# A change to a kernel

A Trainium2 kernel in Tile. Each change is traced through the code before it is run; then its result is given, and at the end why.

## The inputs

From the reference program:

~~~python
kernel_name = 'mk_adj_resnorm_d1_adj_512_9267eb'
def setup_inputs(seed: int = 0):
    np.random.seed(seed)
    _w = jnp.asarray
    def _rec_inputs():
        import jax
        import jax.numpy as jnp
        _gk = jax.random.key(seed)
        x = -0.0002928 + 1 * jax.random.normal(jax.random.fold_in(_gk, 1), (16, 1024, 512), jnp.float32)
        _w = (1.0 + jnp.arange(1024, dtype=jnp.float32)) ** -0.5
        _w = _w / _w.mean()
        _pij = jnp.clip(0.00390625 * _w[:, None] * _w[None, :], 0.0, 1.0)
        _a = jax.random.uniform(jax.random.fold_in(_gk, 2), (1024, 1024)) < _pij
        _af = _a.astype(jnp.float32)
        adj = _af
        return x, adj
    x, adj = _rec_inputs()
    def _L0_gnn_setup():
        import jax, jax.numpy as jnp
        import numpy as np
        B, N, D, H = (4, 2048, 512, 8)
        HD = D // H
        key = jax.random.key(seed)
        ks = jax.random.split(key, 10)
        x = jax.random.normal(ks[0], (B, N, D), dtype=jnp.float32)
        adj = (jax.random.uniform(ks[1], (N, N)) < 0.1).astype(jnp.float32)
        s = 1.0 / np.sqrt(D)
        Wq = jax.random.normal(ks[2], (D, D), dtype=jnp.float32) * s
        Wk = jax.random.normal(ks[3], (D, D), dtype=jnp.float32) * s
        Wv = jax.random.normal(ks[4], (D, D), dtype=jnp.float32) * s
        Wo = jax.random.normal(ks[5], (D, D), dtype=jnp.float32) * s
        bq = jnp.zeros((D,), jnp.float32)
        bk = jnp.zeros((D,), jnp.float32)
        bv = jnp.zeros((D,), jnp.float32)
        bo = jnp.zeros((D,), jnp.float32)
        return {'x': x, 'adj': adj, 'Wq': Wq, 'bq': bq, 'Wk': Wk, 'bk': bk, 'Wv': Wv, 'bv': bv, 'Wo': Wo, 'bo': bo}
    _L0_gnn_all = _L0_gnn_setup()
    _L0_gnn_in = {k: v for k, v in _L0_gnn_all.items() if k in ('Wq', 'bq', 'Wk', 'bk', 'Wv', 'bv', 'Wo', 'bo', )}
    del _L0_gnn_all
    return {
        "x": x,
        "adj": adj,
        "L0_gnn_Wq": _L0_gnn_in["Wq"],
        "L0_gnn_bq": _L0_gnn_in["bq"],
        "L0_gnn_Wk": _L0_gnn_in["Wk"],
        "L0_gnn_bk": _L0_gnn_in["bk"],
        "L0_gnn_Wv": _L0_gnn_in["Wv"],
        "L0_gnn_bv": _L0_gnn_in["bv"],
        "L0_gnn_Wo": _L0_gnn_in["Wo"],
        "L0_gnn_bo": _L0_gnn_in["bo"],
    }
~~~

## The kernel

This version passes the check below. Parts that the changes do not touch are left out, as marked.

~~~python
from contextlib import ExitStack
import concourse.bass as bass
import concourse.tile as tile
from concourse import mybir
from concourse.bass import ds, ts
from concourse.bass_types import dram_disjoint_views
from concourse.masks import make_identity
from concourse._compat import with_exitstack
F32 = mybir.dt.float32
BF16 = mybir.dt.bfloat16
I32 = mybir.dt.int32
AF = mybir.ActivationFunctionType
# ... lines 13 to 18 left out
RANGE = 1e-25, 1e25
OWN = (2, 1, 2, 3, 4, 5, 5, 7)
BLOCKS = (0, 0, 0, 0, 0, 0, 1, 5)
DEGREE = (8, 8, 8, 8, 8, 8, 16, 80)
AHEAD = 8
KG_BUFS, Q_BUFS, QT_BUFS, PV_BUFS, Y_BUFS = 8, 5, 3, 5, 6
NO_ROW = 65536.0
LONE, ONE_KEY, ONE_KEY_AT, ONE_KEY_LAST = 64, 1, (7, 4), (3, 0)
PAIRED_FROM, SPARED = 2, 56
LONE_TILE, MORE_TILE, MORE_AT = 8, 9, (5, 0)
CUT = 0.0158
LAZY = 2
SPILL = (*(8 * b + t for b in range(4, 12) for t in (3, 6)), 45, 69, 93, 102, 103, 106, 107)
STORED = {*SPILL, *(i for i in range(10, 102) if i % 8 in (2, 4, 5, 7)), *(i for i in range(102, 128) if i % 8 > 1)}
LATE = 12
AHEAD_LAST = 11
ROWS = 3
EARLY = 13
FIRST = 11
LEAD_IN = 39
FRONT_BY = -14
SEGMENT = 64
TOP = 8
ADJ_AT = {-36: (0,), -35: (1, 2), -34: (3, 4), -33: (5,), -32: (6, 7)}
CHECKS_AT = -27
BIAS_AT = -8
MORE_RANKS_AT = 1
NORMS_AT = 18
LOOK_FROM = -17
REST_FROM = {7: -24, 6: -6}
PRODUCT = 0.86
SUM = 0.87
TRANSPOSE = 0.44
LEAD_SHARE = 3.3
# ... lines 53 to 58 stand in the diff
    B, N, D = x.shape
    HD = D // HEADS
    NPAIR = D // P
    NT = N // P
    HALF = N // 2
    scale = 1.0 / HD ** 0.5
    with tc.tile_pool(name="gwork", bufs=1) as work, tc.tile_pool(name="gsmall", bufs=2) as small, \
            tc.tile_pool(name="gpsum", bufs=1, space=bass.MemoryType.PSUM) as psum:
        W = dict(W)
        for name, w in (("k", wk), ("v", wv)):
            W[name] = work.tile([P, NPAIR, D], F32, name=f"g_w{name}")
            nc.sync.dma_start(W[name], w.rearrange("(c p) e -> p c e", p=P))
        neg_half = work.tile([P, 1], F32, name="g_neg_half")
        nc.gpsimd.memset(neg_half, -0.5)
        with tc.For_i(0, B, 1) as b:
            xs = work.tile([P, NT, D], F32, name="g_x")
            nc.sync.dma_start(xs, x[ds(b, 1), :, :].rearrange("o (t p) d -> p (o t) d", p=P))
            xT = work.tile([P, NPAIR, N], F32, name="g_xT")
            for c in range(NPAIR):
                p = psum.tile([P, 2, HALF], F32, tag="g_big", name=f"g_pxT_{c}", bufs=3)
                for t in range(NT):
                    nc.tensor.transpose(p[:, t // 4, ts(t % 4, P)], xs[:, t, ts(c, P)], ident)
                nc.vector.tensor_copy(xT[:, c, :], p.rearrange("p a n -> p (a n)"))
            v = work.tile([P, NT, D], F32, name="g_v")
            for t in range(NT):
                p = psum.tile([P, 2, HALF], F32, tag="g_big", name=f"g_pv_{t}", bufs=3)
                for c in range(NPAIR):
                    nc.tensor.matmul(p[:, 0, :], xT[:, c, ts(t, P)], W["v"][:, c, :], start=(c == 0), stop=(c == NPAIR - 1))
                nc.scalar.copy(v[:, t, :], p[:, 0, :])
            oT = work.tile([P, NPAIR, N], F32, name="g_oT")
            for hp in range(NPAIR):
                qk = []
                for i, name in enumerate("qk"):
                    p = psum.tile([P, 2, HALF], F32, tag="g_big", name=f"g_p{name}_{hp}", bufs=3)
                    for c in range(NPAIR):
                        for n in range(2):
                            nc.tensor.matmul(
                                p[:, n, :], W[name][:, c, ts(hp, P)], xT[:, c, ts(n, HALF)],
# ... lines 97 to 104 left out
                    qk.append(s)
# ... lines 106 to 137 left out
            for t in range(NT):
                p = psum.tile([P, 2, HALF], F32, tag="g_big", name=f"g_po_{t}", bufs=3)
                for c in range(NPAIR):
                    nc.tensor.matmul(p[:, 0, :], oT[:, c, ts(t, P)], W["o"][:, c, :], start=(c == 0), stop=(c == NPAIR - 1))
# ... lines 142 to 168 left out
):
    nc = tc.nc
    B, N, D = x.shape
    HD = D // HEADS
    NPAIR = D // P
# ... lines 174 to 178 left out
    NS = sum(BLOCKS)
    NB = NS + sum(OWN)
    first = [sum(BLOCKS[:t]) for t in range(NT)]
# ... lines 182 to 185 left out
    for t in range(len(SHORT), NT):
        own.append(own[-1] + (OWN[t - 1] if t > len(SHORT) else SHORT_KEYS))
    NK = own[-1] + OWN[-1]
    NBT = NB - OWN[ONE_KEY]
    assert OWN[ONE_KEY] == 1 and BLOCKS[ONE_KEY] == 0
    const = ctx.enter_context(tc.tile_pool(name="const", bufs=1))
    ident = const.tile([P, P], F32, name="ident")
    make_identity(nc, ident)
    W = {}
    for name in "qo":
        W[name] = const.tile([P, NPAIR, D], F32, name=f"w{name}")
# ... lines 197 to 203 left out
    with ExitStack() as main:
        one = main.enter_context(tc.tile_pool(name="one", bufs=1))
        work = main.enter_context(tc.tile_pool(name="work", bufs=1))
        small = main.enter_context(tc.tile_pool(name="small", bufs=4))
        psum = main.enter_context(tc.tile_pool(name="psum", bufs=1, space=bass.MemoryType.PSUM))
        dram = main.enter_context(tc.tile_pool(name="dram", bufs=1, space=bass.MemoryType.DRAM))
        def fill_psum(name):
            return psum.tile([P, HALF], F32, tag="fill", name=name, bufs=4)
# ... lines 212 to 224 left out
        before = one.tile([P, P], F32, name="before")
# ... lines 226 to 229 left out
        B11, B21, B22, T1, T2, T3, T4 = (
# ... lines 231 to 258 left out
        ADJ = []
# ... lines 260 to 288 left out
        def loads():
            load_w(W["q"], wq)
# ... lines 291 to 295 left out
            load_w(B21, wk[HD2:D, :])
# ... lines 297 to 300 left out
            load_w(W["o"], wo)
# ... lines 302 to 304 left out
            for i in range(1, ROWS):
                nc.scalar.dma_start(q_rows[i][ds(ONE_KEY * P, P), :], zeros[:, 0:D])
# ... lines 307 to 314 left out
            combined.append(True)
            yield
            nc.vector.tensor_tensor(T3, B22, B12[0], op=OP.subtract)
            nc.vector.tensor_tensor(T4, B21, T2, op=OP.subtract)
# ... lines 319 to 323 left out
        def bias_setup():
# ... lines 325 to 337 left out
            for c in range(NPAIR):
                nc.tensor.matmul(pb, bvb[:, c, :], W["o"][:, c, :], start=(c == 0), stop=(c == NPAIR - 1))
# ... lines 340 to 367 left out
        now, plan, rest, urgent, known, waiting, combined = [0], {}, {}, [], [], [], []
        def later(k, fn):
            plan.setdefault(now[0] + k, []).append(fn)
        def later_last(k, fn):
            rest.setdefault(now[0] + k, []).append(fn)
        def most(t, scratch, copied):
            nc.vector.tensor_tensor(scratch, ADJ[t], place, op=OP.mult)
            nc.vector.max(out=asked[:, t, 2:], in_=scratch)
            nc.scalar.activation(copied, ADJ[t], AF.Copy, accum_out=asked[:, t, 1:2])
        def ranks():
            yield
            for t in range(NT):
                ADJ.append(work.tile([P, N], F32, tag="kvg", name=f"adj_{t}", bufs=KG_BUFS))
# ... lines 381 to 384 left out
            while now[0] <= max(ADJ_AT):
                for t in ADJ_AT.get(now[0], ()):
# ... lines 387 to 419 left out
            nc.sync.dma_start(ranked[:, ONE_KEY, :], order[LONE:LONE + P, :])
# ... lines 421 to 423 left out
            known.append(True)
# ... lines 425 to 436 left out
            for tiles, K in ((slice(0, short), SHORT_KEYS), *((slice(t, t + 1), OWN[t]) for t in range(short, NT))):
                n = tiles.stop - tiles.start
                rows, at = ranked[:, tiles, 2:2 + K], own[tiles.start]
                missing = absent[:, at:at + n * K].rearrange("p (t k) -> p t k", t=n)
                nc.vector.tensor_scalar(missing, rows, 0.0, None, op0=OP.is_lt)
                nc.vector.scalar_tensor_tensor(
                    key_row[:, NS + at:NS + at + n * K].rearrange("p (t k) -> p t k", t=n), missing, NO_ROW, rows,
# ... lines 444 to 451 left out
        def more_ranks():
            A, M, L, X = range(4)
            for col, at, lo, hi in ((A, 0, SPARED, SPARED + P), (M, 0, LONE + P, 2 * P), (M, LONE, LONE + P, 2 * P), (L, 0, 0, SPARED), (L, SPARED, 0, SPARED)):
                nc.sync.dma_start(others[at:at + hi - lo, col, :], order[lo:hi, :])
# ... lines 456 to 487 left out
            at = NS + NK
            nc.vector.tensor_copy(key_row[:, at:at + 1], others[:, A, 2:3])
            nc.vector.tensor_copy(key_row[:, at + 3:at + 4], others[:, X, 2:3])
            missing, rows = absent[:, NK:NK + 2], others[:, M, 2:4]
            nc.vector.tensor_scalar(missing, rows, 0.0, None, op0=OP.is_lt)
            nc.vector.scalar_tensor_tensor(key_row[:, at + 1:at + 3], missing, NO_ROW, rows, op0=OP.mult, op1=OP.max)
            nc.vector.tensor_scalar(missing, missing, -NEG, None, op0=OP.mult)
            yield
            for h in range(HEADS):
                sq = work.tile([P, D], F32, tag="ysq", name=f"sq_wq_{h}", bufs=1)[:, 0:NPAIR * HD].rearrange("p (c d) -> p c d", c=NPAIR)
                nc.scalar.activation(sq, W["q"][:, :, ts(h, HD)], AF.Square, accum_out=wq_norm[:, h:h + 1])
                if h % 2:
                    yield
        def lookups():
            at = NS + NK
            groups = [[NS + own[t] + i for i in range(OWN[t])] for t in range(NT)]
            groups += [[first[t] + i for i in range(BLOCKS[t])] for t in range(len(SHORT), NT)]
            groups.append(list(range(at, at + 4)))
            for i, group in enumerate(groups):
# ... lines 507 to 515 left out
                def copy(lo=lo, hi=hi):
                    if lo == at:
                        nc.vector.scalar_tensor_tensor(
                            found_place[:, at + 1:at + 3], shifts[0].to_broadcast([P, 2]), N + 1.0, found_place[:, at + 1:at + 3],
                            op0=OP.mult, op1=OP.add,
                        )
                        nc.vector.scalar_tensor_tensor(
                            found_place[:, at + 3:], shifts[1], N + 1.0, found_place[:, at + 3:], op0=OP.mult, op1=OP.add
                        )
                    nc.vector.tensor_copy(place_row[:, lo:hi], found_place[:, lo:hi])
                    looked.append(lo)
                later(3, copy)
# ... lines 528 to 535 left out
        def edges(t):
# ... lines 537 to 593 left out
                yield
            step = min(nb, HALF // (J + 3))
            assert step * J <= D
            for i0 in range(0, nb, step):
                n = min(step, nb - i0)
                g0 = first[t] + i0
                pg = fill_psum(f"pe_{t}_{i0}")
                g = pg[:, 0:n * (J + 3)].rearrange("p (n j) -> p n j", n=n)
                for i in range(n):
                    nc.tensor.matmul(g[:, i, :], of[:, ts(i0 + i, P)], kl, start=True, stop=True)
                yield
                e = small.tile([P, 2, n], F32, tag=f"ee{n}", name=f"ee_{t}_{i0}", bufs=1)
                m = work.tile([P, D], F32, tag="qk", name=f"em_{t}_{i0}", bufs=2)[:, 0:n * J].rearrange("p (n j) -> p n j", n=n)
                nc.vector.tensor_tensor(e[:, 0, :], placed[:, i0:i0 + n], g[:, :, J], op=OP.subtract)
                nc.vector.tensor_tensor(
                    m, place[:, None, 0:J].to_broadcast([P, n, J]), e[:, 0, :, None].to_broadcast([P, n, J]),
                    op=OP.is_equal,
                )
                nc.vector.tensor_tensor(m, g[:, :, 0:J], m, op=OP.mult)
                nc.vector.tensor_reduce(e[:, 1, :], m, axis=AX.X, op=OP.add)
                nc.vector.tensor_scalar(e[:, 1, :], e[:, 1, :], -1.0, None, op0=OP.add)
                nc.vector.tensor_scalar(e[:, 0, :], e[:, 1, :], 0.0, NO_ROW, op0=OP.is_lt, op1=OP.mult)
                nc.vector.tensor_tensor(key_row[:, g0:g0 + n], e[:, 1, :], e[:, 0, :], op=OP.max)
                nc.vector.tensor_copy(query_row[:, g0:g0 + n], g[:, :, J + 2])
                nc.vector.tensor_copy(query_row0[:, g0:g0 + n], g[:, :, J + 1])
            for i0 in range(0, nb, 4):
                n = min(4, nb - i0)
                pt = fill_psum(f"pof_{t}_{i0}")
                for i in range(n):
                    nc.tensor.transpose(pt[:, ts(i, P)], of[:, ts(i0 + i, P)], ident)
                yield
                nc.scalar.copy(
                    sums[:, first[t] + i0:first[t] + i0 + n, :], pt[:, 0:n * P].rearrange("p (n q) -> p n q", n=n)
# ... lines 627 to 632 stand in the diff
            if b < B:
                if b and not known:
                    waiting.append((b, t))
                    return
                X[b, t] = work.tile([P, D], F32, tag="x", name=f"x_{b}_{t}", bufs=3)
                if b:
                    gather_x(X[b, t], b, t)
                else:
                    nc.sync.dma_start(X[b, t], x[b, ds(t * P, P), :])
        def transpose_x(b, t):
            def pe():
                xs = X.pop((b, t))
                p = fill_psum(f"pxT_{b}_{t}")
                for c in range(NPAIR):
                    nc.tensor.transpose(p[:, ts(c, P)], xs[:, ts(c, P)], ident)
                def out():
                    XT[b, t] = work.tile([P, D], F32, tag="xT", name=f"xT_{b}_{t}", bufs=4)
                    nc.scalar.copy(XT[b, t], p)
                    n = b * NT + t + 3
                    if t == 0 and b >= PAIRED_FROM:
                        if not merged(b):
                            BOTH[b // 2] = work.tile([P, 2, NPAIR, P], F32, tag="place", name=f"both_{b}", bufs=1)
                        nc.scalar.copy(
                            BOTH[b // 2].rearrange("p w c (h n) -> p h c w n", h=2)[:, b % 2],
                            p.rearrange("p (c w n) -> p c w n", c=NPAIR, w=2),
                        )
                        sq = work.tile([P, D], F32, tag="ysq", name=f"sq_x_{b}", bufs=1)
                        nc.scalar.activation(sq[0:LONE, :], xs[0:LONE, :], AF.Square, accum_out=x_norm[0:LONE, b:b + 1])
                    if b * NT + t in STORED:
                        nc.sync.dma_start(residual[b * NT + t], xs)
                        later(2, lambda: load_x(n // NT, n % NT))
                    else:
                        load_x(n // NT, n % NT)
# ... lines 666 to 671 stand in the diff
                    nc.vector.tensor_tensor(s[2], x0[:, 0:HD2], x1[:, 0:HD2], op=OP.subtract)
                    nc.vector.tensor_tensor(s[1], s[0], x0[:, 0:HD2], op=OP.subtract)
                    nc.vector.tensor_tensor(s[3], x0[:, HD2:D], s[1], op=OP.subtract)
# ... lines 675 to 681 stand in the diff
                p = PS[name]
                nc.tensor.matmul(p, lhs(c), w[:, c, :], start=(c == 0), stop=(c == NPAIR - 1))
# ... lines 684 to 690 stand in the diff
                nc.scalar.activation(sq, s[:, ts(h, P)], AF.Square, scale=scale, accum_out=sums[:, h:h + 1])
        def norm(b, t, k):
            if b not in NRM:
                NRM[b] = work.tile([P, NT, NPAIR], F32, tag="nrm", name=f"nrm_{b}", bufs=2)
            squares(f"k_{b}_{t}", k, NRM[b][:, t, :])
        def pair(b, j):
            tt = 2 * j, 2 * j + 1
            R = {}
            def new_kv(i):
                KV[b, tt[i]] = work.tile([P, 2 * D], F32, tag="kv", name=f"kv_{b}_{tt[i]}", bufs=5)
                return KV[b, tt[i]]
            def out_q(i, p):
                assert gathered[0] >= start[max(0, b - ROWS + 1)]
                tag, bufs = ("q", 2) if b or j else ("y", Y_BUFS)
                q = work.tile([P, D], F32, tag=tag, name=f"q_{b}_{tt[i]}", bufs=bufs)
                nc.vector.scalar_tensor_tensor(q, p, scale, bq_bc, op0=OP.mult, op1=OP.add)
                later(1, lambda: nc.sync.dma_start(q_rows[b % ROWS][ds(tt[i] * P, P), :], q))
            def out_k(i, p):
                kv = new_kv(i)
                nc.scalar.copy(kv[:, 0:D], p)
                later_last(1, lambda: norm(b, tt[i], kv[:, 0:D]))
            def out_v(i, p):
                nc.scalar.copy(KV[b, tt[i]][:, D:], p)
                send(i)
            def send(i):
                assert b < PAIRED_FROM or gathered[0] >= start[max(0, b // 2 * 2 - 2)]
                kv = KV[b, tt[i]]
                rows, base = kv_of(b)
                for lo, hi in ((0, LONE), (LONE + P, 2 * P)) if b and tt[i] == 0 else ((tt[i] * P - (LONE if b and tt[i] == 1 else 0), None),):
                    hi = lo + P if hi is None else hi
                    part = slice(0 if lo % P == 0 or hi - lo == P else LONE, P if hi - lo == P or lo else LONE)
                    later(1, lambda lo=lo, hi=hi, part=part: nc.sync.dma_start(rows[base + lo:base + hi, :], kv[part, :]))
                R["sent"] = R.get("sent", 0) + 1
                if R["sent"] == 2:
                    later(1, add_v)
                    if j == NT // 2 - 1:
                        later(2 if b else 3, lambda: urgent.append(mean_pe))
            def add_v():
                kv = [KV.pop((b, t))[:, D:] for t in tt]
                if j == 0:
                    VSUM[b] = work.tile([P, D], F32, tag="vsum", name=f"vsum_{b}", bufs=1)
                    nc.vector.tensor_tensor(VSUM[b], kv[0], kv[1], op=OP.add)
                else:
                    for v in kv:
                        nc.vector.tensor_tensor(VSUM[b], VSUM[b], v, op=OP.add)
            def mean_pe():
                p = fill_psum(f"pm_{b}")
                nc.tensor.matmul(p[0:1, :], mean, VSUM.pop(b), start=True, stop=True)
                def out():
                    m = work.tile([1, D], F32, tag="q", name=f"mean_{b}", bufs=2)
                    nc.scalar.copy(m, p[0:1, :])
                    rows, base = kv_of(b)
                    nc.sync.dma_start(rows[base + N:base + N + 1, D:], m)
                    set_up[b] = True
                    nc.vector.tensor_reduce(gmax[:, b:b + 1], NRM.pop(b), axis=AX.XY, op=OP.max)
                later(1, out)
            def lone_product():
                def high(a):
                    return a.bitcast(BF16).rearrange("p (n two) -> p n two", two=2)[:, :, 1]
                def pe():
                    p = fill_psum(f"phat_{b}")
                    both = BOTH.pop(b // 2)
                    for c in range(NPAIR):
                        nc.tensor.matmul(
                            p, high(both[:, 0, c, :]), high(W["q"][:, c, :]), start=(c == 0), stop=(c == NPAIR - 1)
                        )
                    norms = small.tile([P, HEADS], F32, tag="hat", name=f"hat_{b}", bufs=1)
                    def out():
                        for h in range(HEADS):
                            sq = work.tile([P, P], BF16, tag="sq", name=f"sq_hat_{b}_{h}", bufs=2)
                            nc.scalar.activation(
                                sq[:, 0:HD], p[:, ts(h, HD)], AF.Square, scale=scale, accum_out=norms[:, h:h + 1]
# ... lines 763 to 779 stand in the diff
            if (b, j) == (0, 0):
                def plain(i, name, top, bottom, out):
                    def unit(c):
                        if c == 0:
                            PS[name] = fill_psum(name)
                        w = top() if c < 2 else bottom
                        nc.tensor.matmul(PS[name], XT[b, tt[i]][:, ts(c, P)], w[:, c % 2, :], start=(c == 0), stop=(c == 3))
                        if c == 3:
                            p = PS.pop(name)
                            later(1, lambda: out(i, p))
                    return [(PRODUCT, lambda c=c: unit(c), None) for c in range(NPAIR)]
                units = q0 + q1 + xt
                for i in range(2):
                    units += plain(i, f"pk_{i}", lambda: B11, B21, out_k)
                for i in range(2):
                    units += plain(i, f"pv_{i}", lambda: B12[0], B22, out_v)
                return units
# ... lines 797 to 820 stand in the diff
                nc.vector.tensor_tensor(temp("g"), R["p7"], R["w"], op=OP.add)
# ... lines 822 to 842 stand in the diff
            units += q1
            units += unit("p4", lambda: a(1, 1), T4, True, out_k1, None)
            units += unit("z", s(4), B22, False, out_v0, "v1")
            return units
        loaded, half, wide = {}, [], []
        def gather_x(y, b, t):
            nc.gpsimd.indirect_dma_start(
                out=y, out_offset=None, in_=x_rows,
                in_offset=bass.IndirectOffsetOnAxis(ap=asked_row[:, t:t + 1], axis=0), element_offset=b * N * D,
            )
        def rows_of(b, t):
            if t == LONE_TILE or t == 0 and merged(b):
                n, col, base = (2 * SPARED, NT + 2, b - 1) if t else (P, NT + 1, b - 1)
            elif t == MORE_TILE:
                n, col, base = (LONE - SPARED) * (B - PAIRED_FROM), NT + 3, 0
            else:
                n, col, base = P, NT if t == ONE_KEY and b >= PAIRED_FROM else t, b
            return n, asked_row[0:n, col:col + 1], base * N * D
        def load_y(b, t, k=None):
            if k is None:
                Y[b, t] = work.tile([P, D], F32, tag="y", name=f"y_{b}_{t}", bufs=Y_BUFS)
            else:
                if k % 2 == 0:
                    tag = ("t1", "t2", "t3", "t4", "b11", "b21", "b22")[k // 2 % 7]
                    wide.append(work.tile([P, 2, D], F32, tag=tag, name=f"y_{b}_{t}", bufs=1))
                Y[b, t] = wide[-1][:, k % 2, :]
            loaded[b, t] = now[0]
            if number(b, t) in STORED:
                nc.sync.dma_start(Y[b, t], residual[b * NT + t])
            else:
                n, rows, offset = rows_of(b, t)
                nc.gpsimd.indirect_dma_start(
                    out=Y[b, t][0:n, :], out_offset=None, in_=x_rows,
                    in_offset=bass.IndirectOffsetOnAxis(ap=rows, axis=0), element_offset=offset,
                )
        def load_lone(b):
# ... lines 879 to 884 left out
            later(4, lambda: complete(b, LONE_TILE, Y.pop((b, "mean")), True))
        def keep_mean(b, p):
# ... lines 887 to 889 left out
            if merged(b):
                later(2, lambda: lone_tiles.append(b))
        def reload(b, t, k):
# ... lines 893 to 895 left out
            later(2, lambda: done.append((b, t)))
        def finish(b, t):
            mean_row = t == ONE_KEY and b >= PAIRED_FROM
            plain = bool(fronts) or mean_row
            biased = not plain and now[0] < total and number(b, t) in (*SPILL, -1)
            if not plain and not biased and (b, t) != closes[total - 1]:
                nc.vector.tensor_tensor(Y[b, t], Y[b, t], bo_bc, op=OP.add)
            def out(p):
                OT.pop((b, t))
                if mean_row:
                    keep_mean(b, p)
                if not fronts and total - 4 < now[0] < total:
                    later(total - now[0], lambda: complete(b, t, p, plain))
                else:
                    complete(b, t, p, plain)
            units = product(f"po_{b}_{t}", lambda c: OT[b, t][:, ts(c, P)], W["o"], out)
            if biased:
# ... lines 913 to 916 left out
                units.insert(2, (BIAS, bias, None))
            return units
        def complete(b, t, p, plain):
            n, rows, offset = rows_of(b, t)
            y, p = Y[b, t][0:n, :], p[0:n, :]
            ending = not fronts and now[0] >= total - 1
# ... lines 923 to 925 left out
            else:
                second = bool(half)
                if not second:
                    half.append([small.tile([P, 2, 5], F32, name="stats_2", bufs=5)])
# ... lines 930 to 947 left out
            def norm_out():
                nc.scalar.activation(y, y, AF.Identity, bias=st[:, 4:5], scale=st[:, 3:4])
                if not fronts and now[0] >= total:
                    later_last(1, store)
                else:
                    later(2, store)
# ... lines 954 to 958 left out
            def store():
# ... lines 960 to 963 left out
                del Y[b, t]
            later_last(0 if ending else 1, spread)
            if ending and (b, t) == closes[total - 1]:
                for step in (centre, variance, power, last_norm_out):
                    later(1, step)
            elif ending:
                later(1, variance)
                later(1, power)
                later_last(1, shift)
                later_last(1, norm_out)
            elif single:
                late = 1 if fronts else 0
                later(2 + late, variance)
                later(3 + late, power)
                later(4 + 2 * late, shift)
                later_last(5 + 2 * late, norm_out)
            elif second:
                later(3, variance)
                mate_shift, mate_norm_out = half.pop()[1]
# ... lines 983 to 989 left out
                later(4, powers)
                shift_at = 6 if fronts else min(6, max(5, total - now[0]))
                later(shift_at, shifts)
                later_last(shift_at, mate_norm_out)
                later_last(7 if shift_at == 6 else 5, norm_out)
            else:
                later(3, variance)
                mine = half[0]
                mine.append((shift, norm_out))
                def alone():
                    if half and half[0] is mine:
                        half.pop()
                        power()
                        later(2, shift)
                        later_last(3, norm_out)
                later(6, alone)
        KG, QG, PV, PSUM, QT, RDEN, V1 = {}, {}, {}, {}, {}, {}, {}
        def blocks_of(b, t):
# ... lines 1008 to 1012 left out
            for j, i in enumerate(deep):
                own.insert(left + j * (spread + 1), i)
            return own
        def batch_blocks(b):
            tiles = [t for t in tiles_of(b) if t != ONE_KEY]
# ... lines 1018 to 1028 left out
        for n, (b, t, i) in enumerate(blocks):
# ... lines 1030 to 1032 left out
        start = [min(n for n, block in enumerate(blocks) if block[0] == b) for b in range(B)] + [len(blocks)]
# ... lines 1034 to 1042 left out
        def gather(n):
            b, t, i = blocks[n]
            assert i < OWN[t] or t in listed
            assert not b or (NS + own[t] if i < OWN[t] else first[t]) in looked
            assert not merged(b) or NS + NK in looked
            at = one_key_at(b)
            if (t, i) == ((at[0], 0) if at[1] else (at[0] - 1, 0)):
                g = NS + own[ONE_KEY] if b < PAIRED_FROM else NS + NK
# ... lines 1051 to 1056 left out
            if merged(b) and (t, i) == (0, 0):
# ... lines 1058 to 1064 left out
                later(4, lambda: nc.sync.dma_start(more_rows[first_row:first_row + n2, :], more[0:n2, :]))
                if b == B - 1:
                    later(7, load_more)
# ... lines 1068 to 1076 left out
            else:
                g = first[t] + i - OWN[t]
# ... lines 1079 to 1091 left out
        def products(n):
            b, t, i = blocks[n]
            if t == 0 and i == 0 and b < PAIRED_FROM:
                norms = small.tile([P, NPAIR], F32, tag="lone", name=f"lone_{b}", bufs=1)
                later_last(0, lambda q=QT[b, t]: squares(f"q_{b}", q, norms, lone))
                later(2, lambda: nc.vector.tensor_reduce(lone_norm[:, b:b + 1], norms, axis=AX.X, op=OP.max))
            if i < OWN[t]:
                q = QT[b, t] if i < OWN[t] - 1 else QT.pop((b, t))
            else:
                q = QG.pop(n)
            QK[n] = work.tile([P, D], F32, tag="qk", name=f"qk_{n}", bufs=2)
            nc.vector.tensor_tensor(QK[n], q, KG[n][:, 0:D], op=OP.mult)
        def scores(n):
            S[n] = small.tile([P, HEADS], F32, tag="s", name=f"s_{n}", bufs=4)
            nc.vector.tensor_reduce(S[n], QK.pop(n).rearrange("p (h d) -> p h d", d=HD), axis=AX.X, op=OP.add)
        def exponentials(n):
# ... lines 1108 to 1112 left out
            at = NK + i if t == 0 and merged(b) else own[t] + i
            bias = absent[:, at:at + 1] if i < OWN[t] else 0.0
            nc.scalar.activation(PV[n][:, D:], S.pop(n), AF.Exp, bias=bias)
# ... lines 1116 to 1121 left out
        def weigh(n):
            v, pv = KG.pop(n), PV[n]
# ... lines 1124 to 1134 left out
        def add_own(n):
            b, t, i = blocks[n]
            pv = PV.pop(n)
# ... lines 1138 to 1141 left out
        def add_up(n):
# ... lines 1143 to 1146 left out
            m, pv = sums[:, first[t] + i, :], PV.pop(n)
# ... lines 1148 to 1150 left out
        def normalise(b, t):
            pv = PV.pop((b, t))
# ... lines 1153 to 1157 left out
            if BLOCKS[t]:
                s = PSUM.pop((b, t))
# ... lines 1160 to 1173 left out
            if t == order_of[-1]:
                r = RDEN.pop(b)
                for k, op in enumerate((OP.min, OP.max)):
                    nc.vector.tensor_reduce(ends[:, k, b:b + 1], r, axis=AX.XY, op=op)
        def turn(b, t, o):
            def transpose():
# ... lines 1180 to 1182 left out
                def out():
# ... lines 1184 to 1187 left out
                    if number(b, t) in SPILL:
                        later(1, lambda: nc.sync.dma_start(spill[b * NT + t], OT.pop((b, t))))
                        spilled.append((b, t))
                    else:
                        later(1, lambda: done.append((b, t)))
                later(1, out)
            later(1, lambda: urgent.append(transpose))
            if not fronts:
                coming.append((b, t))
        def guard():
            g = small.tile([P, 8], F32, name="g", bufs=1)
            for k, norms in enumerate((lone_norm, gmax, check, bk_norm, lone_hat, x_norm, bq_norm)):
# ... lines 1200 to 1231 left out
            nc.vector.tensor_tensor(r[:, 18:19], r[:, 18:19], r[:, 17:18], op=OP.mult)
            nc.vector.tensor_scalar(r[:, 18:19], r[:, 18:19], LIMIT, None, op0=OP.is_le)
            nc.vector.tensor_tensor(r[:, 19:20], r[:, 18:19], r[:, 16:17], op=OP.mult)
            while now[0] <= total:
                yield
            g = small.tile([P, 4], F32, name="gr", bufs=1)
            for k, op in enumerate((OP.min, OP.max)):
                nc.vector.tensor_reduce(g[:, k:k + 1], ends[:, k, :], axis=AX.X, op=op)
                nc.vector.tensor_scalar(g[:, 2 + k:3 + k], g[:, k:k + 1], RANGE[k], None, op0=(OP.is_ge, OP.is_le)[k])
            nc.vector.tensor_tensor(g[:, 0:1], g[:, 2:3], g[:, 3:4], op=OP.mult)
            pg = fill_psum("pgt3")
            nc.tensor.transpose(pg[0:1, 0:P], g[:, 0:1], ident)
            yield
            nc.vector.tensor_reduce(r[:, 20:21], pg[0:1, 0:P], axis=AX.X, op=OP.min)
            nc.vector.tensor_tensor(r[:, 21:22], r[:, 19:20], r[:, 20:21], op=OP.mult)
            nc.vector.tensor_scalar(flag, r[:, 21:22], -1.0, 1.0, op0=OP.mult, op1=OP.add)
            guarded.append(True)
        out_rows = {
            (b, t): out_views[b * (NT + 2) + t].rearrange("b n d -> (b n) d") for b in range(B) for t in range(NT + 2)
        }
        lone_tiles = []
        done, coming, spilled, gathered, fronts, guarded = [], [], [], [0], [], []
        total = len(blocks)
        def kept_y():
            return sum(t == "mean" or number(b, t) not in SPILL for b, t in Y)
        def load_of(n):
            b, t, i = blocks[n]
            had = 2.0 + (not by_act(min(n + 1, total - 1))) + (0 < i < OWN[t])
            if n == 0 or n - 1 in closes:
                had += 3.0 if BLOCKS[blocks[n - 1][1]] else 1.3
            return had
        def paced(share, n):
            if n >= total:
# ... lines 1265 to 1270 stand in the diff
        prep.setdefault(BIAS_AT, []).append(bias_setup())
        prep.setdefault(NORMS_AT, []).append(bias_norms())
        prep.setdefault(CHECKS_AT, []).append(checks())
        preps = [loads(), ranks()]
        prep.setdefault(start[B - 1] + 8, []).append(guard())
        prep.setdefault(start[1], []).append(bias_pieces())
        prep.setdefault(MORE_RANKS_AT, []).append(more_ranks())
        prep.setdefault(LOOK_FROM, []).append(lookups())
        with tc.manual_schedule():
            fronts += transpose_x(0, 0) + transpose_x(0, 1)
            fronts_by = []
            for b in range(B):
                for j in range(NT // 2):
                    fronts += pair(b, j)
                fronts_by.append(sum(u[0] for u in fronts))
            fronts_time = fronts_by[-1]
            def needed(b, part):
                b += int(part)
                if b >= B:
                    return fronts_time
                return fronts_by[b - 1] + (part - int(part)) * (fronts_by[b] - fronts_by[b - 1])
            finishing, last_finish, reloads, last_reload = [], -LEAD_IN, 0, 0
            fronts_end = start[B - 1] - 12
            credit = 0.0
            for t in range(3):
                load_x(0, t)
            n = -LEAD_IN
            while n < total or plan or rest or urgent or done or finishing or spilled or lone_tiles or not guarded:
                now[0] = n
                if n < 0:
                    share = START_SHARE if n > FRONT_BY else LEAD_SHARE if n > -LEAD_IN else TRANSPOSE * 1.5
                elif n >= start[LATE + 1]:
                    share = sum(u[0] for u in fronts) / max(fronts_end - n, 1) + NS * SUM / NBT if fronts else LAST_SHARE
                elif n in start:
# ... lines 1305 to 1309 left out
                    share = (max(0.0, left - goal) + kept * NPAIR * PRODUCT + NS * SUM) / (start[b + 1] - start[b])
# ... lines 1311 to 1325 left out
                if 0 <= n < total and blocks[n][1:] == one_key_at(blocks[n][0]):
                    turn(blocks[n][0], ONE_KEY, V1.pop(blocks[n][0]))
                if 0 <= n < total and blocks[n] == (B - 1, *MORE_AT):
                    turn(B - 1, MORE_TILE, V1.pop("more"))
                for fn in plan.pop(n, ()):
                    fn()
                if 0 <= n + 2 < total and by_act(n + 2):
                    weigh(n + 2)
                for fn in rest.pop(n, ()):
                    fn()
                credit += paced(share, n) if n >= 0 else share
                if 0 <= n < total and blocks[n][2] >= OWN[blocks[n][1]]:
                    add_up(n)
                    credit -= SUM
                for tile_done in done[:0 if fronts and len(done) < LAZY else 1 if fronts else 2] + coming:
                    if tile_done not in loaded and kept_y() < 5:
                        load_y(*tile_done)
                if lone_tiles and kept_y() < 4:
                    load_lone(lone_tiles.pop(0))
                coming[:] = [t for t in coming if t not in loaded]
                if spilled and not fronts and n > last_reload + 1 and len(Y) - kept_y() < 7:
                    reload(*spilled.pop(0), reloads)
                    reloads, last_reload = reloads + 1, n
                first_unit = True
                while credit > 0 or urgent:
                    if urgent and not (first_unit and fronts):
                        urgent.pop(0)()
                        continue
                    if (
                        not finishing and len(done) > (LAZY if fronts else 0) and n > loaded.get(done[0], n) + 1
                        and n > last_finish + bool(fronts) and not total - 2 <= n < total
                    ):
                        finishing = finish(*done.pop(0))
                        last_finish = n
                    units = finishing or fronts
                    if not units:
                        if urgent:
# ... lines 1363 to 1375 stand in the diff
                credit = min(credit, 2 * share)
                while known and waiting:
                    load_x(*waiting.pop(0))
                preps += prep.pop(n, [])
                preps = [g for g in preps if next(g, True) is None]
                n += 1
    word = nc.values_load(
        flag[0:1, 0:1], min_val=0, max_val=1, skip_runtime_bounds_check_because="the guard writes 0 or 1"
    )
    with tc.If(word > 0):
        tile_general(tc, ident, W, wk, wv, bias_qk, bo_bc, x, adj, out)
_INS = ['x', 'adj', 'L0_gnn_Wq', 'L0_gnn_bq', 'L0_gnn_Wk', 'L0_gnn_bk', 'L0_gnn_Wv', 'L0_gnn_bv', 'L0_gnn_Wo', 'L0_gnn_bo']
_OUTS = [((16, 1024, 512), 'float32')]
def kernel(**inputs):
    import numpy as _np
    import concourse.bacc as _bacc
    import concourse.tile as _tile
    from concourse import mybir as _mybir
    from concourse.bass_utils import run_bass_kernel_spmd as _run
    nc = _bacc.Bacc("TRN2", target_bir_lowering=False, num_devices=1)
    arrays, args = {}, []
    for name in _INS:
        a = _np.ascontiguousarray(inputs[name])
        arrays[f"in_{name}_dram"] = a
        args.append(nc.dram_tensor(f"in_{name}_dram", a.shape, _mybir.dt.from_np(a.dtype), kind="ExternalInput").ap())
    for i, (shape, dtype) in enumerate(_OUTS):
        dt = _mybir.dt.from_np(_np.dtype(dtype))
        args.append(nc.dram_tensor(f"out_{i}_dram", shape, dt, kind="ExternalOutput").ap())
    with _tile.TileContext(nc) as tc:
        kernel_body(tc, *args)
    r = _run(nc, [arrays], core_ids=[0])
    got = tuple(r.results[0][f"out_{i}_dram"] for i in range(len(_OUTS)))
    return got[0]
~~~

## The check

Each version is built for the chip and then run in the instruction-level simulator with its race detector on. The run must end, and the outputs must be finite and agree with the reference within bounds. A version can fail by a data race, a semaphore race, a deadlock, NaN or inf, wrong values, a read of memory that it has not written, or a refusal by the build. The simulator fills memory that was never written with NaN and refuses most reads of bytes that still belong to an earlier tile. Tile gives a tile its slot at its first write; tiles of one tag take their slots in the order in which the code first writes them, while other ready work may be reordered; a deadlock over slots is found when the kernel is built.

## Change 1, to the kernel above

~~~diff
--- before.py
+++ after.py
@@ -53,6 +53,7 @@
 START_SHARE = 2.0
 LAST_SHARE = 3.4
 BIAS = 0.22
+LOOK = 10
 P = 128
 def tile_general(tc, ident, W, wk, wv, bias_qk, bo_bc, x, adj, out):
     nc = tc.nc
@@ -627,6 +628,7 @@
                 )
             listed.add(t)
         BOTH = {}
+        busy = {"x": 0, "z": 0, "p6": 0, "p7": 0, "s": 0}
         X, XT, SX, KV, VSUM, NRM, Y, OT, PS = {}, {}, {}, {}, {}, {}, {}, {}, {}
         set_up = {}
         def load_x(b, t):
@@ -666,6 +668,10 @@
                     if t % 2 and (b, t) != (0, 1):
                         later(1, combine)
                 def combine():
+                    if busy["s"]:
+                        later(1, combine)
+                        return
+                    busy["s"] = 3
                     s = [work.tile([P, HD2], F32, tag=f"s{i}", name=f"s{i}_{b}_{t}", bufs=1 + i // 4) for i in (1, 2, 3, 4)]
                     x0, x1 = XT[b, t - 1], XT[b, t]
                     nc.vector.tensor_tensor(s[0], x1[:, 0:HD2], x1[:, HD2:D], op=OP.add)
@@ -675,7 +681,7 @@
                     SX[b, t // 2] = s
                 later(1, out)
             return [(TRANSPOSE, pe, lambda: (b, t) in X)]
-        def product(name, lhs, w, out):
+        def product(name, lhs, w, out, ready=None):
             def unit(c):
                 if c == 0:
                     PS[name] = fill_psum(name)
@@ -684,7 +690,7 @@
                 if c == NPAIR - 1:
                     del PS[name]
                     later(1, lambda: out(p))
-            return [(PRODUCT, lambda c=c: unit(c), None) for c in range(NPAIR)]
+            return [(PRODUCT, lambda c=c: unit(c), ready) for c in range(NPAIR)]
         def squares(name, s, sums, scale=1.0):
             for h in range(NPAIR):
                 sq = work.tile([P, P], BF16, tag="sq", name=f"sq_{name}_{h}", bufs=2)
@@ -763,17 +769,17 @@
                             )
                     later_last(1, out)
                     later(3, lambda: nc.vector.tensor_reduce(lone_hat[:, b // 2:b // 2 + 1], norms, axis=AX.X, op=OP.max))
-                return [(4 * BIAS, pe, None)]
+                return [(4 * BIAS, pe, lambda: (b, 0) in XT)]
             def lhs(i):
                 return lambda c: XT[b, tt[i]][:, ts(c, P)]
             q0, q1 = (
-                product(f"pq_{b}_{tt[i]}", lhs(i), W["q"], lambda p, i=i: out_q(i, p)) if b == 0 or tt[i] != ONE_KEY else []
+                product(f"pq_{b}_{tt[i]}", lhs(i), W["q"], lambda p, i=i: out_q(i, p), lambda i=i: (b, tt[i]) in XT) if b == 0 or tt[i] != ONE_KEY else []
                 for i in range(2)
             )
             if j == 0 and b >= PAIRED_FROM:
                 q0 = []
                 if merged(b):
-                    q0 = product(f"pq_{b}_0", lambda c: BOTH[b // 2][:, 1, c, :], W["q"], lambda p: out_q(0, p))
+                    q0 = product(f"pq_{b}_0", lambda c: BOTH[b // 2][:, 1, c, :], W["q"], lambda p: out_q(0, p), lambda: (b, 0) in XT)
                     q0 += lone_product()
             n = b * NT + 2 * j + 2
             xt = [u for t in (n, n + 1) if t < B * NT for u in transpose_x(t // NT, t % NT)]
@@ -797,24 +803,36 @@
             def a(i, h):
                 return XT[b, tt[i]][:, ts(h, HD2)]
             def unit(bank, left, right, first, after, need):
+                def ready():
+                    if (b, j) not in SX or not combined or need is not None and R.get(need, now[0]) >= now[0]:
+                        return False
+                    behind = {"p7": "p6", "p4": "p7", "z": "p7"}.get(bank)
+                    return not first or not busy.get(bank) and (behind is None or behind in R)
                 def pe():
                     if first:
+                        busy[bank] = 2 if bank == "p7" else bank != "p4"
                         R[bank] = fill_psum(f"p{bank}_{b}_{j}") if bank[0] == "p" else psum.tile(
                             [P, HALF], F32, tag=bank, name=f"{bank}_{b}_{j}", bufs=1
                         )
                     l = left()
+                    if any(l is t for t in SX[b, j][:3]):
+                        busy["s"] -= 1
                     for c in range(2):
                         nc.tensor.matmul(
                             R[bank], l[:, ts(c, P)], right[:, c, :], start=(first and c == 0), stop=(c == 1),
                             skip_group_check=True,
                         )
                     later(1, after)
-                return [(2 * PRODUCT, pe, lambda: (need is None or need in R) and (b, j) in SX and bool(combined))]
+                return [(2 * PRODUCT, pe, ready)]
             def temp(name):
                 R[name] = work.tile([P, D], F32, tag=name, name=f"{name}_{b}_{j}", bufs=1)
                 return R[name]
             def out_e():
                 nc.scalar.copy(temp("e"), R["x"])
+                R["copied"] = now[0]
+            def out_k0():
+                out_k(0, R["x"])
+                busy["x"] = 0
             def out_w():
                 nc.vector.tensor_tensor(temp("w"), R["p6"], R["e"], op=OP.add)
             def out_g():
@@ -822,21 +840,24 @@
             def out_k1():
                 kv = KV[b, tt[1]]
                 nc.vector.tensor_tensor(kv[:, 0:D], R["p4"], R["g"], op=OP.add)
+                busy["p7"] -= 1
                 send(1)
                 later_last(1, lambda: norm(b, tt[1], kv[:, 0:D]))
             def out_v1():
                 nc.vector.tensor_tensor(new_kv(1)[:, D:], R["z"], R["g"], op=OP.add)
-                R["v1"] = True
+                R["v1"] = now[0]
+                busy["p7"] -= 1
             def out_v0():
                 nc.vector.tensor_tensor(KV[b, tt[0]][:, D:], R["z"], R["w"], op=OP.add)
                 send(0)
+                busy["z"] = busy["p6"] = 0
             def s(i):
                 return lambda: SX[b, j][i - 1]
             units = []
             units += unit("x", lambda: a(0, 0), B11, True, out_e, None)
             units += unit("p6", s(2), T2, True, out_w, None)
             units += q0
-            units += unit("x", lambda: a(0, 1), B21, False, lambda: out_k(0, R["x"]), "e")
+            units += unit("x", lambda: a(0, 1), B21, False, out_k0, "copied")
             units += unit("p7", s(3), T3, True, out_g, None)
             units += xt
             units += unit("z", s(1), T1, True, out_v1, None)
@@ -1265,6 +1286,13 @@
                 return share
             b = blocks[n][0]
             return share * load_of(n) * (start[b + 1] - start[b]) / sum(load_of(m) for m in range(start[b], start[b + 1]))
+        def next_unit(units):
+            for i, (cost, _, ready) in enumerate(units[:LOOK]):
+                if cost == TRANSPOSE and i:
+                    return None
+                if not ready or ready():
+                    return i
+            return None
         prep = {}
         for t, n in REST_FROM.items():
             prep.setdefault(n, []).append(edges(t))
@@ -1363,13 +1391,13 @@
                             urgent.pop(0)()
                             continue
                         break
-                    cost, fn, ready = units[0]
-                    if ready and not ready():
+                    at = next_unit(units)
+                    if at is None:
                         if urgent:
                             urgent.pop(0)()
                             continue
                         break
-                    del units[0]
+                    cost, fn, _ = units.pop(at)
                     fn()
                     credit -= cost
                     first_unit = False
~~~

### Trace

1. Hunks in order.
 - `LOOK = 10`: a window length.
 - `busy`: Python counters for bank x, bank z, the p6 and p7 tiles (tag "fill") and tags s1 to s3.
 - `combine` is put off while `busy["s"]`, and otherwise sets it to 3.
 - `product` takes a `ready`.
 - `lone_product` and the q products wait for `XT`.
 - `unit` gets a new `ready`, the `busy` sets and the s count-down.
 - `out_e` stamps "copied"; `out_k0` frees x; `out_k1` and `out_v1` count p7 down; `out_v0` frees z and p6.
 - x's second unit needs "copied".
 - `next_unit` takes the first ready unit of ten and does not pass a transpose. The pop uses its index.
 No shape, tag size or operand changes.

2. Which units can overtake? A pair's list is x1, p6, q0, x2, p7, xt (two transposes), z1, q1, p4, z2. `if cost == TRANSPOSE and i: return None` fences each xt: when a transpose runs, everything before it has been issued. The lone unit costs 4*0.22 = 0.88, not 0.44, so it is no fence. One region is therefore z1, q1, p4, z2 of pair j, then x1, p6, q0, x2, p7 of pair j+1. Finishing units all have ready None, so index 0 is taken as before.

3. Can p6(j) pass x1(j), so that `out_w` meets a missing "e"? Both need SX(j) and `combined`; x1 also needs `busy["x"]` to be 0. x2(j-1) is issued at step n0 or earlier, before xt(j-1). `out_k0` runs at n0+1, while SX(j) comes no sooner than n0+2 (`later(1, out)`, `later(1, combine)`). So x1 is ready whenever p6 is, and stands ahead of it.

4. Tag "e", one slot: `out_e` of j+1 against `out_w` of j. p6(j) lies before xt(j) and x1(j+1) after it, so `out_w` of j enters the plan first. The read precedes the new first write.

5. Tags "w" and "g", one slot each. w(j) is last read in `out_v0`, and p6(j+1) needs `busy["p6"]`, which only `out_v0` zeroes. g(j) is read in `out_v1` and `out_k1`; `busy["p7"]` starts at 2 and each takes one off. `behind` makes p7 follow p6, and z1 and p4 follow p7, so each producer's out function is appended to the plan no later than its consumer's. These orders hold.

6. Can p4 run before z1, so that `out_k1` indexes a missing `KV[b, tt[1]]`? z1 has the extra test `busy["z"]`. Yet p7(j) in R implies p6(j), which implies that `out_v0` of j-1 ran, and that line zeroes z as well. z1 is then ready whenever p4 is and stands first, so `new_kv(1)` comes first.

7. Banks x and z. x2 needs "copied" older than the current step, so `out_e`'s ScalarE read is issued before the accumulating matmul. z2 likewise waits for "v1". A new x tile comes after `out_k0`, a new z tile after `out_v0`; Tile orders the engines. Each bank has one group, and its first matmul carries start. The Trainium skill's PSUM page says start clears bits over the bank and quadrants written; nothing else shares these banks.

8. Tags s1 to s3: `combine` sets 3; p6 (s2), p7 (s3) and z1 (s1) each take one through `l is t`. z2's s4 is outside `[:3]`, and the slices of XT are other objects. The next `combine` is thus issued after all three readers. s4 has two slots: the reader z2(j-1) lies before xt(j), hence before combine(j+1). No circular wait forms, since z1(j) needs nothing of j+1.

9. XT, four slots: the copy for pair j+2 follows xt(j+1), before which q1(j) and p4(j) were issued. combine(j+1), put off, still reads its own two tiles, whose units are unissued. BOTH: q0 and `lone_product` share one ready and q0 stands first, so the pop comes after its last read. KV, five slots: where the KV tiles have the tag to themselves, kv(j+1,0) needs only the tile five earlier, of pair j-2.

10. "fill", four slots: can open tiles starve it? p6, q0 and p7 can open in one step, three tiles, all with outs at the next. xt then waits for x2. After x2 come two transposes, q1 and p4, four tiles, no more than the old sequence p7, xt, z1, q1, p4 could produce in a row. A half-done q product may now be interleaved with p6, but stays ready and finishes soon. The step credits set exact counts, and shares in left-out lines are not seen.

11. Moved weight reads. `loads` has `combined.append(True)`, `yield`, then the writes of T3 and T4. With `combined` set at the end of step m, T3 is written at the end of m+1. Formerly p7 stood behind x2, which needed "e" (written in m+2). Now p7 needs only p6 in R and can pass x2. Can p7 be issued in m+1, reading T3 unwritten?

12. Lead-in by hand. At -39, credit 0.66, two transposes, leaving -0.22. At -38 and -37, four q units each. At -36, two transposes and three plain units. SX(0,1) is formed at -34. The plain units (16) run through -35, -34 and -33 and end at -32, with credit 1.36 left.
 - If `combined` came by the end of -33: x1 at -32 makes credit -0.36, and p7 falls at -31 or later, after T3's write at the end of -32 at the latest.
 - With m = -32: two q0 units at -32, then x1 and p6 at -31 leave -0.5; p7 at -30 follows T3's write at the end of -31.
 - With m = -31 or later: q0 is done, credit reaches 4.52, and x1, p6, p7 fall in one step before T3's write.

13. Which m holds depends on the yields in left-out lines of `loads`. `B12[0]` is read by pv_0's first unit at -34, so loading is that far by then. Eight yields or more before `combined` are needed for the fault; the printed lines do not show them. T4 is safer: p4 lies behind x2.

14. Pacing: x2 comes one step later than before. A pair's chain is about 4 to 5 steps (x1 at s, x2 at s+2, SX at s+4), against 19.8/3.3 = 6 steps of work in the lead-in. Batch 0 is not delayed by it. VSUM: the next batch's first add comes at least two steps after `mean_pe` turns urgent, and urgent work is drained each step.

15. Weighing: slot, bank and name orders all close. The riskiest new access is p7's read of T3, closed for m up to -32 by the credit count of step 12. If `combined` came later, the read would be of unwritten memory (G). A pass is forecast, with that reserve.

Verdict before the run: it passes the check (chance of passing: 66 in 100).

### Result

The version passed the check. It also gave the right result on a Trainium2 chip.

## Why change 1 passed

A near version deadlocked:

~~~text
DeadlockException: Deadlock detected!
Tile w_1_2_1384 (needed by I-1385, InstTensorTensor from kernel.py::837) is waiting for a slot of tag 'w' of pool 'work' (bufs=1); all of that tag's slots are held by w_1_1_1121.
Tile x_2_1_1525 (needed by I-1528, InstDMACopy from kernel.py::868) is waiting for a slot of tag 'x' of pool 'work' (bufs=3); all of that tag's slots are held by x_1_6_1012, x_1_7_1372, x_2_0_1376.
Tile poff_6_1455 (needed by I-1456, InstMatmult from kernel.py::580) is waiting for a slot of tag 'fill' of pool 'psum' (bufs=4); all of that tag's slots are held by poT_0_0_1442, pp6_1_2_1342, pp7_1_2_1449, pq_1_4_1404.
[cut]
~~~

From that version to this one (the hunks that bear on the fault; 4 others are left out):

~~~diff
--- before.py
+++ after.py
@@ -630,5 +629,5 @@
             listed.add(t)
         BOTH = {}
-        busy = {"x": False, "z": False, "s": 0}
+        busy = {"x": 0, "z": 0, "p6": 0, "p7": 0, "s": 0}
         X, XT, SX, KV, VSUM, NRM, Y, OT, PS = {}, {}, {}, {}, {}, {}, {}, {}, {}
         set_up = {}
@@ -808,8 +807,9 @@
                     if (b, j) not in SX or not combined or need is not None and R.get(need, now[0]) >= now[0]:
                         return False
-                    return not first or not busy.get(bank)
+                    behind = {"p7": "p6", "p4": "p7", "z": "p7"}.get(bank)
+                    return not first or not busy.get(bank) and (behind is None or behind in R)
                 def pe():
                     if first:
-                        busy[bank] = bank in ("x", "z")
+                        busy[bank] = 2 if bank == "p7" else bank != "p4"
                         R[bank] = fill_psum(f"p{bank}_{b}_{j}") if bank[0] == "p" else psum.tile(
                             [P, HALF], F32, tag=bank, name=f"{bank}_{b}_{j}", bufs=1
@@ -841,4 +841,5 @@
                 kv = KV[b, tt[1]]
                 nc.vector.tensor_tensor(kv[:, 0:D], R["p4"], R["g"], op=OP.add)
+                busy["p7"] -= 1
                 send(1)
                 later_last(1, lambda: norm(b, tt[1], kv[:, 0:D]))
@@ -846,8 +847,9 @@
                 nc.vector.tensor_tensor(new_kv(1)[:, D:], R["z"], R["g"], op=OP.add)
                 R["v1"] = now[0]
+                busy["p7"] -= 1
             def out_v0():
                 nc.vector.tensor_tensor(KV[b, tt[0]][:, D:], R["z"], R["w"], op=OP.add)
                 send(0)
-                busy["z"] = False
+                busy["z"] = busy["p6"] = 0
             def s(i):
                 return lambda: SX[b, j][i - 1]
~~~

The weakest place is tag "w", which has one slot. `w(j)` is last read in `out_v0`, after z's second unit. `next_unit` now lets p6 of pair j+1 be issued while that unit still waits for "v1". `out_w` would then write the next w before the code writes the read that frees the old one.

The near version gated only x and z: `busy[bank] = bank in ("x", "z")`. Its message fits this. `w_1_2_1384` waits while `w_1_1_1121` holds the only slot, and `pp6_1_2_1342` and `pp7_1_2_1449` occupy two of the four "fill" slots, so `poff_6_1455` waits too. The message is cut and does not print the blocked reader; likely it is `out_v0` of pair (1, 1).

Here `busy["p6"]` is set when p6 opens and is cleared only by `busy["z"] = busy["p6"] = 0`, after `out_v0` has written its read of w. `busy["p7"]` is set to 2 when p7 opens and guards "g" in the same way, and `behind` keeps p7 after p6, and p4 and z after p7. The deciding rule is the check's own, under the `with tc.manual_schedule():` that makes each engine issue its instructions in the order written: tiles of one tag are first written in code order, and a slot needs its last reader. Simulator and chip both passed.

The trace in hindsight. The forecast was right. Step 5 decided it: "p6(j+1) needs `busy["p6"]`, which only `out_v0` zeroes", the guard whose absence matches the near version's waiting w tile. Step 6 uses the same guard to place z1 before p4.

The credit count of step 12 recomputes: 0.66 leaves -0.22, the sixteenth plain unit leaves 1.36, and a late `combined` gives 4.52.



Step 13 rested on the left-out lines of `loads`, and steps 10 and 14 on shares that are partly unseen. The pass settles step 13's doubt for this build: no read of unwritten T3 was reported. It also settles step 10's: the fill tiles do not starve.

To carry over. When a scheduler may issue units out of list order, check for every one-slot tag that the next tile's producer is held back until the code has issued the last read of the old tile, not just that the banks it passes through are free.
